# A change to a kernel

A Trainium2 kernel in Tile for eight cores. Each change is traced through the code before it is run; then its result is given, and at the end why.

## The inputs

From the reference program:

~~~python
kernel_name = 'mk_adaln_d1_jaxref_r8_e7967e'
~~~

The reference program's inputs, by name, type and shape, before any split over the cores:

~~~text
L0_attn_x: bfloat16 [4, 512, 256]
L0_attn_W_K: bfloat16 [16, 128, 256]
L0_attn_W_Q: bfloat16 [16, 128, 256]
L0_attn_W_V: bfloat16 [16, 128, 256]
L0_attn_W_O: bfloat16 [256, 2048]
L0_ffn_down_w: bfloat16 [256, 128]
L0_ffn_down_b: bfloat16 [128]
L0_ffn_up_w: bfloat16 [128, 256]
L0_ffn_up_b: bfloat16 [256]
L0_ffn_router_w: bfloat16 [256, 8]
L0_ffn_router_b: bfloat16 [8]
L0_ffn_shared_w1: bfloat16 [128, 128]
L0_ffn_shared_b1: bfloat16 [128]
L0_ffn_shared_w2: bfloat16 [128, 128]
L0_ffn_shared_b2: bfloat16 [128]
L0_ffn_core_w: bfloat16 [256, 256]
L0_ffn_core_b: bfloat16 [256]
L0_ffn_e0_w1: bfloat16 [128, 128]
L0_ffn_e0_b1: bfloat16 [128]
L0_ffn_e0_w2: bfloat16 [128, 128]
L0_ffn_e0_b2: bfloat16 [128]
L0_ffn_e1_w1: bfloat16 [128, 256]
L0_ffn_e1_b1: bfloat16 [256]
L0_ffn_e1_w2: bfloat16 [256, 128]
L0_ffn_e1_b2: bfloat16 [128]
L0_ffn_e2_w1: bfloat16 [128, 384]
L0_ffn_e2_b1: bfloat16 [384]
L0_ffn_e2_w2: bfloat16 [384, 128]
L0_ffn_e2_b2: bfloat16 [128]
L0_ffn_e3_w1: bfloat16 [128, 512]
L0_ffn_e3_b1: bfloat16 [512]
L0_ffn_e3_w2: bfloat16 [512, 128]
L0_ffn_e3_b2: bfloat16 [128]
L0_ffn_e4_w1: bfloat16 [128, 128]
L0_ffn_e4_b1: bfloat16 [128]
L0_ffn_e4_w2: bfloat16 [128, 128]
L0_ffn_e4_b2: bfloat16 [128]
L0_ffn_e5_w1: bfloat16 [128, 256]
L0_ffn_e5_b1: bfloat16 [256]
L0_ffn_e5_w2: bfloat16 [256, 128]
L0_ffn_e5_b2: bfloat16 [128]
L0_ffn_e6_w1: bfloat16 [128, 384]
L0_ffn_e6_b1: bfloat16 [384]
L0_ffn_e6_w2: bfloat16 [384, 128]
L0_ffn_e6_b2: bfloat16 [128]
L0_ffn_e7_w1: bfloat16 [128, 512]
L0_ffn_e7_b1: bfloat16 [512]
L0_ffn_e7_w2: bfloat16 [512, 128]
L0_ffn_e7_b2: bfloat16 [128]
L0_c: bfloat16 [4, 256]
L0_wmod: bfloat16 [256, 1536]
~~~

## The kernel

This version passes the check below. Parts that the changes do not touch are left out, as marked.

~~~python
import math
from contextlib import ExitStack
import concourse.bass as bass
from concourse import mybir
from concourse.kernels.custom_comms.operand import DstId, remote_transfer
from concourse.libnrt import (
    PhysicalAddress,
    get_dma_mask_from_physical,
    logical_to_physical_core_id,
)
BF = mybir.dt.bfloat16
F32 = mybir.dt.float32
F16 = mybir.dt.float16
ACTF = mybir.ActivationFunctionType
ALU = mybir.AluOpType
POOL = mybir.EngineType.Pool
GUARD_ENGINES = (mybir.EngineType.PE, mybir.EngineType.Activation, mybir.EngineType.DVE, mybir.EngineType.Pool)
# ... lines 18 to 20 left out
NH = 8
SCALE = 1.0 / math.sqrt(128.0)
LN_EPS = 1e-05
# ... lines 24 to 33 left out
def _phys(arm, rank):
    base = arm.logical - arm.logical % 8
    return logical_to_physical_core_id(base + rank, arm.node_id_4, trn_type="TRN2")
def _transfer(arm, dst_rank, src, dst, sem):
# ... lines 38 to 40 left out
    return bin(mask).count("1"), remote_transfer(
# ... lines 42 to 45 left out
        dst=dst,
    )
def kernel(tc, ins, outs):
    nc = tc.nc
    out = outs[0]
    I = {k[3:]: v for k, v in ins.items()}
    with ExitStack() as es:
        sb = es.enter_context(tc.tile_pool(name="sb", bufs=1))
        wk = es.enter_context(tc.tile_pool(name="wk", bufs=2))
        wk4 = es.enter_context(tc.tile_pool(name="wk4", bufs=4))
        wk3 = es.enter_context(tc.tile_pool(name="wk3", bufs=3))
        psc = es.enter_context(tc.tile_pool(name="psc", bufs=4, space=bass.MemoryType.PSUM))
        psz = es.enter_context(tc.tile_pool(name="psz", bufs=2, space=bass.MemoryType.PSUM))
        psg = es.enter_context(tc.tile_pool(name="psg", bufs=2, space=bass.MemoryType.PSUM))
        def sc_tile(dt=F32):
            return psc.tile([128, 512 if dt == F32 else 1024], dt, tag="sc", name="sc")
        def z_tile(dt=F32):
            return psz.tile([128, 512], dt, tag="z", name="z")
# ... lines 64 to 69 stand in the diff
        cT = sb.tile([128, 2], BF, name="cT")
        wmod = sb.tile([128, 2, 1536], BF, name="wmod")
        wm = I["wmod"].rearrange("(k p) j -> p k j", p=128)
        for k in range(2):
# ... lines 74 to 105 stand in the diff
                shared_outs=[recv[0][:], recv[1][:], gat[0][:], gat[1][:]],
# ... lines 107 to 138 stand in the diff
                for k in range(2):
                    nc.tensor.matmul(
                        mp[:, i : i + 1],
                        lhsT=wmod[:, k, first + i * 128 : first + (i + 1) * 128],
                        rhs=scb[:, k : k + 1],
                        start=(k == 0),
                        stop=(k == 1),
                    )
            nc.vector.tensor_copy(mcol[:, dst : dst + 2], mp[:, 0:2])
            nc.vector.tensor_scalar(mcol[:, dst + 2 : dst + 4], mp[:, 2:4], 1.0, None, ALU.add)
        wT = {w: sb.tile([128, 2, NH, 128], BF, name=f"wT{w}") for w in "QKV"}
        def vcopy(o, i):
            nc.vector.tensor_copy(o, i)
        def acopy(o, i):
            nc.scalar.copy(o, i)
        def transpose_w(w, h0, tp, copy):
            tv = tp.rearrange("p (c h q) -> p c h q", c=2, h=4)
            for c in range(2):
                for j in range(4):
                    nc.tensor.transpose(tv[:, c, j, :], wnat[w][:, h0 + j, c * 128 : (c + 1) * 128], ident[:])
# ... lines 159 to 166 stand in the diff
            halves = pair(kind)
            for i, w in enumerate("QK"):
                for c in range(2):
                    nc.tensor.matmul(
                        halves[i], lhsT=wT[w][:, c, h, :], rhs=hT[:, c, :], start=(c == 0), stop=(c == 1)
                    )
                (acopy, vcopy)[i](qkT[:, h, i, :], halves[i])
        def project_v(t, kind):
            halves = pair(kind)
            for hg in range(2):
                for c in range(2):
                    nc.tensor.matmul(
                        halves[hg],
                        lhsT=hT[:, c, t * 128 : (t + 1) * 128],
                        rhs=wT["V"][:, c, hg * 4 : hg * 4 + 4, :],
                        start=(c == 0),
                        stop=(c == 1),
                    )
                (acopy, vcopy)[hg](
                    V[:, t, hg * 4 : hg * 4 + 4, 0:128], halves[hg].rearrange("p (b q) -> p b q", q=128)
                )
        def clamp_bc(first, name):
            gp = g_tile()
            for k in range(2):
                nc.tensor.matmul(
# ... lines 192 to 204 stand in the diff
            tp = g_tile(BF)
            tv = tp[:].rearrange("p (h d) -> p h d", h=4)
            for j in range(4):
                for c in range(2):
                    f0 = (hg * 4 + j) * 128
                    nc.tensor.transpose(tv[:, j, c * 128 : (c + 1) * 128], wO[:, c, f0 : f0 + 128], ident[:])
            nc.vector.tensor_tensor(
# ... lines 212 to 219 stand in the diff
            for t in range(4):
                for c in range(2):
# ... lines 222 to 227 stand in the diff
                )
            transpose_w("Q", 4, sc_tile(BF)[:], acopy)
            transpose_w("K", 4, sc_tile(BF)[:], vcopy)
            project_qk(0, "z")
            project_qk(1, "sc")
            project_qk(2, "sc")
            transpose_w("V", 0, g_tile(BF)[:], acopy)
            project_qk(3, "z")
# ... lines 236 to 243 stand in the diff
            transpose_wo(0, ga)
            project_v(1, "z")
            mpz2 = g_tile()
            mod_cols(768, 4, mpz2)
            project_v(2, "sc")
            transpose_wo(1, ga)
            project_v(3, "sc")
        down_w = sb.tile([128, 2, 128], BF, name="down_w")
        nc.sync.dma_start(out=down_w[:], in_=I["ffn_down_w"].rearrange("(c p) l -> p c l", p=128))
        rw = sb.tile([128, 2, 8], BF, name="rw")
        nc.sync.dma_start(out=rw[:], in_=I["ffn_router_w"].rearrange("(c p) l -> p c l", p=128))
        rb = sb.tile([128, 8], BF, name="rb")
        nc.sync.dma_start(
            out=rb[:], in_=I["ffn_router_b"].rearrange("(o e) -> o e", o=1).broadcast_to([128, 8])
# ... lines 258 to 261 left out
        off = [0, 1, 3, 6, 10, 11, 13, 16]
        NCH = 20
        w1 = sb.tile([128, NCH + 1, 128], BF, name="w1")
        w2 = sb.tile([128, NCH + 1, 128], BF, name="w2")
        for e, h in enumerate(HID):
            n = h // 128
            o = off[e]
# ... lines 269 to 271 left out
            nc.sync.dma_start(
                out=w2[:, o : o + n, :], in_=I[f"ffn_e{e}_w2"].rearrange("(n q) l -> q n l", q=128)
            )
        for i, nm in enumerate(("shared_b1", "down_b", "shared_b2")):
            nc.sync.dma_start(
                out=brow[NCH + i : NCH + i + 1, :], in_=I[f"ffn_{nm}"].rearrange("(o p) -> o p", o=1)
            )
        for e, h in enumerate(HID):
            n = h // 128
            nc.sync.dma_start(out=b2[e : e + 1, :], in_=I[f"ffn_e{e}_b2"].rearrange("(o p) -> o p", o=1))
            nc.sync.dma_start(
                out=w1[:, off[e] : off[e] + n, :], in_=I[f"ffn_e{e}_w1"].rearrange("l (n q) -> l n q", q=128)
            )
        nc.sync.dma_start(out=w1[:, NCH, :], in_=I["ffn_shared_w1"][:, :])
        nc.sync.dma_start(out=w2[:, NCH, :], in_=I["ffn_shared_w2"][:, :])
# ... lines 287 to 293 left out
        ones = sb.tile([8, 128], BF, name="ones")
        nc.gpsimd.memset(ones[:], 1.0)
        onec = sb.tile([128, 1], F32, name="onec")
        nc.gpsimd.memset(onec[:], 1.0)
        sel = sb.tile([32, NCH + 1, 128], BF, name="sel")
        nc.gpsimd.memset(sel[:], 1.0)
        nc.gpsimd.affine_select(
            out=sel[:], in_=sel[:], pattern=[[-1, NCH + 1], [0, 128]], compare_op=ALU.is_equal,
            fill=0.0, base=0, channel_multiplier=1,
# ... lines 303 to 306 left out
        rbf = sb.tile([128, 8], F32, name="rbf")
        nc.gpsimd.tensor_tensor(rbf[:], rb[:], costv[:], ALU.add)
        R = [sb.tile([128, NH, 2], F32, name=f"R{p}") for p in range(2)]
        zT = [sb.tile([128, NH, 256], BF, name=f"zT{p}") for p in range(2)]
# ... lines 311 to 314 left out
        def scores(p, g):
            if p == 0:
                for h in (2 * g, 2 * g + 1):
                    s = sc_tile()
# ... lines 319 to 323 left out
                    nc.scalar.activation(pT[:].rearrange("p b q -> p (b q)"), s[:, 0:384], ACTF.Exp, scale=SCALE)
                    nc.gpsimd.affine_select(
                        out=pT[:, 0:3:2, :], in_=pT[:, 0:3:2, :], pattern=[[0, 2], [1, 128]],
                        compare_op=ALU.is_ge, fill=0.0, base=0, channel_multiplier=-1,
                    )
                    ptile[0, h] = pT
            else:
                q = qkT[:, g, 0, :]
                k = qkT[:, g, 1, :]
                s = sc_tile()
                s2 = sc_tile()
# ... lines 335 to 342 left out
                nc.scalar.activation(
                    pT[:, 0:3].rearrange("p b q -> p (b q)"), s[:, 0:384], ACTF.Exp, scale=SCALE
                )
                nc.gpsimd.affine_select(
                    out=pT[:, 0:3:2, :], in_=pT[:, 0:3:2, :], pattern=[[0, 2], [1, 128]],
                    compare_op=ALU.is_ge, fill=0.0, base=0, channel_multiplier=-1,
                )
                nc.scalar.activation(
                    pT[:, 3:7].rearrange("p b q -> p (b q)"), s2[:], ACTF.Exp, scale=SCALE
# ... lines 352 to 354 left out
        def attend(p, h):
            pT = ptile[p, h]
            z = z_tile()
            for t, blocks in enumerate(BLK[p]):
                for i, (j, b) in enumerate(blocks):
                    nc.tensor.matmul(
                        z[:, t * 129 : (t + 1) * 129], lhsT=pT[:, b, :], rhs=V[:, j, h, 0:129],
                        start=(i == 0), stop=(i == len(blocks) - 1),
                    )
            zv = z[:, 0:258].rearrange("p (t q) -> p t q", t=2)
            nc.vector.reciprocal(R[p][:, h, :], zv[:, :, 128])
            if h % 2 == 0:
                znt[p, h // 2] = wk3.tile([128, 2, 2, 128], BF, tag="zn", name="zn")
            nc.vector.tensor_tensor(
                znt[p, h // 2][:, h % 2], zv[:, :, 0:128],
                R[p][:, h, :].unsqueeze(2).broadcast_to([128, 2, 128]), ALU.mult,
            )
        def transpose_z(p, g, copy):
            tp = g_tile(BF)
            tv = tp[:, 0:512].rearrange("p (i t q) -> p i t q", i=2, t=2)
            for i in range(2):
                for t in range(2):
                    nc.tensor.transpose(tv[:, i, t, :], znt[p, g][:, i, t, :], ident[:])
# ... lines 378 to 392 stand in the diff
                    nk = 2 * p + t + 1
                    s = z_tile()
                    n = nk * 128
                    nc.tensor.matmul(
                        s[:, 0:n], lhsT=qkT[:, h, 0, (nk - 1) * 128 : n], rhs=qkT[:, h, 1, 0:n], start=True, stop=True
                    )
                    sf = wk.tile([128, 512], F32, tag="fs", name="fs")
                    vcopy(sf[:, 0:n], s[:, 0:n])
                    nc.gpsimd.affine_select(
                        out=sf[:, n - 128 : n], in_=sf[:, n - 128 : n], pattern=[[-1, 128]],
                        compare_op=ALU.is_ge, fill=-1e30, base=0, channel_multiplier=1,
                    )
                    m = wk.tile([128, 2], F32, tag="fm", name="fm")
                    nc.vector.reduce_max(m[:, 0:1], sf[:, 0:n], axis=mybir.AxisListType.X)
                    nc.vector.tensor_scalar(sf[:, 0:n], sf[:, 0:n], m[:, 0:1], None, ALU.subtract)
                    nc.scalar.activation(sf[:, 0:n], sf[:, 0:n], ACTF.Exp, scale=SCALE)
                    nc.vector.reduce_sum(m[:, 1:2], sf[:, 0:n], axis=mybir.AxisListType.X)
                    nc.vector.reciprocal(m[:, 1:2], m[:, 1:2])
                    pn = wk.tile([128, 512], BF, tag="fp", name="fp")
                    nc.vector.tensor_scalar(pn[:, 0:n], sf[:, 0:n], m[:, 1:2], None, ALU.mult)
                    tp = g_tile(BF)
                    for j in range(nk):
                        nc.tensor.transpose(tp[:, j * 128 : (j + 1) * 128], pn[:, j * 128 : (j + 1) * 128], ident[:])
                    pt = wk.tile([128, 512], BF, tag="ft", name="ft")
                    vcopy(pt[:, 0:n], tp[:, 0:n])
                    z = z_tile()
                    for j in range(nk):
                        nc.tensor.matmul(
                            z[:, 0:128], lhsT=V[:, j, h, 0:128], rhs=pt[:, j * 128 : (j + 1) * 128],
                            start=(j == 0), stop=(j == nk - 1),
# ... lines 423 to 428 stand in the diff
            a = wk.tile([128, 16], F32, tag="ka", name="ka")
            rv = R[p][:].rearrange("p h t -> p (h t)")
            nc.vector.tensor_scalar(a[:], rv, 2.0**-60, None, ALU.is_ge)
            nc.vector.scalar_tensor_tensor(a[:], rv, 2.0**60, a[:], ALU.is_le, ALU.mult)
            ksum[p] = wk.tile([128, 1], F32, tag="kb", name="kb")
            nc.vector.reduce_sum(ksum[p][:], a[:], axis=mybir.AxisListType.X)
        def check_2(p):
            ps = g_tile()
            nc.tensor.matmul(ps[0:1, 0:1], lhsT=ksum[p][:], rhs=onec[:], start=True, stop=True)
            okc[p] = sb.tile([1, 1], mybir.dt.int32, name=f"ok{p}")
            vcopy(okc[p][:], ps[0:1, 0:1])
        def guard(p):
            v = nc.values_load(okc[p][0:1, 0:1], engines=GUARD_ENGINES, min_val=0, max_val=2048)
# ... lines 442 to 444 left out
        def send(p):
            for arm in tc.SwitchCoreId([POOL], n=256):
                me = arm.logical % 8
                oth = 1 - me % 2
                n, tr = _transfer(arm, me ^ 1, at[p][:, oth, :], recv[p][:], cc.sems[p])
                assert n == 16
                cc.remote_dma_fused([tr])
            nc.vector.tensor_tensor(
                xa[p][:], at[p][:, bass.ds(half, 1), :].squeeze(1),
                x_sb[:, bass.ds(half + 2 * p, 1), :].squeeze(1), ALU.add,
            )
        h2T = [sb.tile([128, 2, 128], F16, name=f"h2T{p}") for p in range(2)]
        def tiny(name, n=8, dt=F32):
            return wk.tile([128, n], dt, tag=name, name=name)
        def receive(p):
            cc.wait_inc(cc.sems[p], 16, acquire=[recv[p][:]])
            xf = sb.tile([128, 256], F32, name=f"x1_{p}")
            nc.vector.tensor_tensor(xf[:], xa[p][:], recv[p][:], ALU.add)
            x1[p] = xf
            st = tiny("st", 6)
# ... lines 465 to 473 stand in the diff
            nc.vector.tensor_scalar(h2n[:], xf[:], mv2[:, 0:1], rs[:], ALU.subtract, ALU.mult)
            return h2n
        def norm_t(p, h2n):
            tp = g_tile(F16)
            for c in range(2):
                nc.tensor.transpose(tp[:, c * 128 : (c + 1) * 128], h2n[:, c * 128 : (c + 1) * 128], identh[:])
            for c in range(2):
                nc.vector.tensor_scalar(
                    h2T[p][:, c, :], tp[:, c * 128 : (c + 1) * 128], mcol[:, 6 + c : 7 + c], mcol[:, 4 + c : 5 + c],
                    ALU.mult, ALU.add,
                )
        def route_mm(p):
            dn = g_tile()
            for c in range(2):
# ... lines 488 to 507 stand in the diff
            mr = tiny("mr")
            nc.vector.match_replace(mr[:], t2[:], lg[:], 3e38)
            msk = tiny("msk")
# ... lines 511 to 518 stand in the diff
            ex = tiny("ex")
            nc.vector.scalar_tensor_tensor(ex[:], th[:], 1.0, den[:], ALU.add, ALU.mult)
            ssum = tiny("ssum", 1)
            nc.vector.reduce_sum(ssum[:], ex[:], axis=mybir.AxisListType.X)
# ... lines 523 to 540 stand in the diff
            )
            return hp_
        def hid_main(c0, hp_, gh):
            for j in range(min(4, NCH + 1 - c0)):
                nc.tensor.matmul(
                    hp_[:, j * 128 : (j + 1) * 128], lhsT=w1[:, c0 + j, :], rhs=gh[:],
                    start=False, stop=True, skip_group_check=True,
                )
        def hid_act(c0, hp_, hid):
            n = min(4, NCH + 1 - c0)
            nc.scalar.activation(
# ... lines 552 to 571 stand in the diff
                gy[:, 4 * i : 4 * i + 4, :], yp[i][:].rearrange("p (e l) -> p e l", e=4),
                gate[:, 4 * i : 4 * i + 4].unsqueeze(2).broadcast_to([128, 4, 128]), ALU.mult,
            )
        def y_shared(hid, gy):
            ys = g_tile()
            nc.tensor.matmul(ys[:, 0:128], lhsT=hid[:, NCH, :], rhs=w2[:, NCH, :], start=True, stop=True)
            nc.scalar.copy(gy[:, 8, :], ys[:, 0:128])
        def core_mm(gx):
            fo = g_tile()
            nc.tensor.matmul(fo[:, 0:256], lhsT=ones[0:1, :], rhs=obg[:], start=True, stop=False)
# ... lines 582 to 590 stand in the diff
            nc.tensor.matmul(fo[:, 0:256], lhsT=yT[:], rhs=upg[:], start=False, stop=True)
            res = sb.tile([128, 256], BF, name=f"res{p}")
            nc.vector.tensor_tensor(res[:], fo[:, 0:256], x1[p][:], ALU.add)
            return res
        def gather(p, res, queues):
            for arm in tc.SwitchCoreId([POOL], n=256):
                me = arm.logical % 8
                n, tr = _transfer(arm, 0, res[:], gat[p][:, me, :], cc.sems[2 + p])
                cc.remote_dma_fused([tr])
                if me == 0:
                    tot = sum(
                        bin(get_dma_mask_from_physical(_phys(arm, r), arm.pa.phys)).count("1") for r in range(8)
                    )
                    cc.wait_inc(cc.sems[2 + p], tot, acquire=[gat[p][:]])
            ov = out[:, :, :].rearrange("b (f h p) d -> p b f h d", f=2, h=2)
            for hh in range(2):
                queues[hh].dma_start(
                    out=ov[:, :, p, hh, :], in_=gat[p][:].rearrange("p (b h) d -> p b h d", h=2)[:, :, hh, :]
                )
        upg = sb.tile([128, 256], BF, name="upg")
        nc.gpsimd.tensor_tensor(upg[:], up_w[:], gb[:], ALU.mult)
        coreg = sb.tile([128, 2, 256], BF, name="coreg")
        for c in range(2):
            nc.gpsimd.tensor_tensor(coreg[:, c, :], core_w[:, c, :], gb[:], ALU.mult)
        ob = sb.tile([1, 256], F32, name="ob")
        nc.gpsimd.tensor_tensor(ob[:], obr[:, 0, :], obr[:, 1, :], ALU.add)
        obg = sb.tile([1, 256], BF, name="obg")
        nc.gpsimd.tensor_tensor(obg[:], ob[:], gb[0:1, :], ALU.mult)
        nc.gpsimd.tensor_scalar(w2[:, NCH, :], w2[:, NCH, :], 0.1, None, ALU.mult)
        bcol = sb.tile([128, 40], F32, name="bcol")
        gb1 = sb.tile([128, NCH], BF, name="gb1")
        dTn = sb.tile([128, 8], BF, name="dTn")
# ... lines 623 to 629 stand in the diff
            nc.tensor.transpose(bp[:, 32:40], b2[:], ident[0:8, 0:8])
            nc.vector.tensor_copy(bcol[:], bp[:, 0:40])
        def const_mm():
            dps = g_tile()
            for e, h in enumerate(HID):
                n = h // 128
                for j in range(n):
                    nc.tensor.matmul(
                        dps[:, e : e + 1], lhsT=w2[:, off[e] + j, :], rhs=gb1[:, off[e] + j : off[e] + j + 1],
                        start=(j == 0), stop=(j == n - 1),
                    )
            nc.vector.tensor_scalar(dTn[:], dps[:, 0:8], -1.0, None, ALU.mult)
            nc.vector.tensor_tensor(csum[:], bcol[:, 32:40], dps[:, 0:8], ALU.add)
# ... lines 643 to 654 stand in the diff
            for g in range(4):
                attend(0, 2 * g)
                attend(0, 2 * g + 1)
                if g < 2:
                    scores(0, g + 2)
# ... lines 660 to 673 stand in the diff
            transpose_z(1, 0, vcopy)
            guard(0)
            send(0)
            attend(1, 3)
            scores(1, 5)
            bias_cols()
            attend(1, 4)
            scores(1, 6)
            transpose_z(1, 1, vcopy)
            attend(1, 5)
# ... lines 684 to 759 stand in the diff
~~~

## The check

Each version is built for the chip and then run in the instruction-level simulator with its race detector on. The run must end, and the outputs must be finite and agree with the reference within bounds. A version can fail by a data race, a semaphore race, a deadlock, NaN or inf, wrong values, a read of memory that it has not written, or a refusal by the build. The simulator fills memory that was never written with NaN and refuses most reads of bytes that still belong to an earlier tile. Tile gives a tile its slot at its first write; tiles of one tag take their slots in the order in which the code first writes them, while other ready work may be reordered; a deadlock over slots is found when the kernel is built.

## Change 1, to the kernel above

~~~diff
--- before.py
+++ after.py
@@ -64,6 +64,7 @@
         def g_tile(dt=F32):
             return psg.tile([128, 512 if dt == F32 else 1024], dt, tag="g", name="g")
         x_sb = sb.tile([128, 4, 256], BF, name="x_sb")
+        E = mybir.EngineType
         xs = I["attn_x"][0].rearrange("(t p) d -> p t d", p=128)
         for t in (0, 2):
             nc.sync.dma_start(out=x_sb[:, t : t + 2], in_=xs[:, t : t + 2])
@@ -74,32 +75,63 @@
             nc.scalar.dma_start(
                 out=cT[:, k : k + 1], in_=I["c"][0:1, k * 128 : (k + 1) * 128].rearrange("o p -> p o")
             )
-        nc.scalar.dma_start(out=wmod[:, :, 0:512], in_=wm[:, :, 0:512])
         wnat = {w: sb.tile([128, NH, 256], BF, name=f"w{w}") for w in "QKV"}
         for h0 in (0, 4):
             for w in "QK":
                 src = I[f"attn_W_{w}"].rearrange("h p d -> p h d")
                 nc.sync.dma_start(out=wnat[w][:, h0 : h0 + 4], in_=src[:, h0 : h0 + 4])
+            if h0 == 0:
+                nc.sync.dma_start(out=wmod[:, :, 0:512], in_=wm[:, :, 0:512])
         nc.sync.dma_start(out=wnat["V"][:], in_=I["attn_W_V"].rearrange("h p d -> p h d"))
+        nc.sync.dma_start(out=wmod[:, :, 512:1536], in_=wm[:, :, 512:1536])
         wO = sb.tile([128, 2, 1024], BF, name="wO")
         nc.sync.dma_start(out=wO[:], in_=I["attn_W_O"].rearrange("(c p) f -> p c f", p=128))
-        nc.sync.dma_start(out=wmod[:, :, 512:1536], in_=wm[:, :, 512:1536])
-        ident = sb.tile([128, 128], BF, name="ident")
-        nc.gpsimd.memset(ident[:], 1.0)
-        nc.gpsimd.affine_select(
-            out=ident[:], in_=ident[:], pattern=[[-1, 128]], compare_op=ALU.is_equal,
-            fill=0.0, base=0, channel_multiplier=1,
-        )
-        mhalf = sb.tile([128, 4], F32, name="mhalf")
-        nc.vector.memset(mhalf[:], -0.5)
-        warm = sb.tile([128, 4], F32, name="warm")
-        nc.scalar.activation(warm[:], mhalf[:], ACTF.Exp)
-        identh = sb.tile([128, 128], F16, name="identh")
-        nc.gpsimd.tensor_copy(identh[:], ident[:])
         recv = [sb.tile([128, 256], BF, name=f"recv{p}") for p in range(2)]
         gat = [sb.tile([128, 8, 256], BF, name=f"gat{p}") for p in range(2)]
-        for p in range(2):
-            nc.vector.memset(gat[p][:], 0.0)
+        ident = sb.tile([128, 128], BF, name="ident")
+        identh = sb.tile([128, 128], F16, name="identh")
+        mhalf = sb.tile([128, 4], F32, name="mhalf")
+        warm = sb.tile([128, 4], F32, name="warm")
+        V = sb.tile([128, 4, NH, 132], BF, name="V")
+        mv = sb.tile([128, 4, 2], F32, name="mv")
+        rstd = sb.tile([128, 4], F32, name="rstd")
+        hn = sb.tile([128, 4, 256], F16, name="hn")
+        cf = sb.tile([128, 2], F32, name="cf")
+        sc_f = sb.tile([128, 2], F32, name="sc_f")
+        scb = sb.tile([128, 2], BF, name="scb")
+        scbc = sb.tile([128, 2, 128], BF, name="scbc")
+        def rstd_of(mv, n, dst):
+            nc.vector.tensor_scalar(dst, mv, LN_EPS, None, ALU.add)
+            nc.gpsimd.tensor_tensor(dst, dst, mhalf[:, 0:n], ALU.pow)
+        with tc.manual_schedule(engines={E.DVE, E.Pool, E.Activation}):
+            nc.vector.memset(mhalf[:], -0.5)
+            nc.gpsimd.memset(ident[:], 1.0)
+            nc.gpsimd.affine_select(
+                out=ident[:], in_=ident[:], pattern=[[-1, 128]], compare_op=ALU.is_equal,
+                fill=0.0, base=0, channel_multiplier=1,
+            )
+            nc.gpsimd.tensor_copy(identh[:], ident[:])
+            nc.gpsimd.memset(V[:, :, :, 128:129], 1.0)
+            nc.scalar.activation(warm[:], mhalf[:], ACTF.Exp)
+            for p in range(2):
+                nc.vector.memset(gat[p][:], 0.0)
+            for t in range(4):
+                st = wk.tile([128, 6], F32, tag="st", name="st")
+                nc.vector.bn_stats(st[:], x_sb[:, t, :])
+                nc.vector.bn_aggr(mv[:, t, :], st[:])
+                if t % 2:
+                    rstd_of(mv[:, t - 1 : t + 1, 1], 2, rstd[:, t - 1 : t + 1])
+            nc.scalar.activation(cf[:], cT[:], ACTF.Exp, scale=-1.0)
+            nc.vector.tensor_scalar(cf[:], cf[:], 1.0, None, ALU.add)
+            nc.vector.reciprocal(cf[:], cf[:])
+            for t in range(4):
+                nc.vector.tensor_scalar(
+                    hn[:, t, :], x_sb[:, t, :], mv[:, t, 0:1], rstd[:, t : t + 1], ALU.subtract, ALU.mult
+                )
+                if t == 1:
+                    nc.vector.tensor_tensor(sc_f[:], cf[:], cT[:], ALU.mult)
+                    nc.vector.tensor_copy(scb[:], sc_f[:])
+            nc.vector.tensor_copy(scbc[:], sc_f[:].unsqueeze(2).broadcast_to([128, 2, 128]))
         cc = es.enter_context(
             tc.collective(
                 replica_groups=[list(range(8))],
@@ -107,32 +139,6 @@
                 sems=4,
             )
         )
-        def rstd_of(mv, n, dst):
-            nc.vector.tensor_scalar(dst, mv, LN_EPS, None, ALU.add)
-            nc.gpsimd.tensor_tensor(dst, dst, mhalf[:, 0:n], ALU.pow)
-        mv = sb.tile([128, 4, 2], F32, name="mv")
-        rstd = sb.tile([128, 4], F32, name="rstd")
-        hn = sb.tile([128, 4, 256], F16, name="hn")
-        for t in range(4):
-            st = wk.tile([128, 6], F32, tag="st", name="st")
-            nc.vector.bn_stats(st[:], x_sb[:, t, :])
-            nc.vector.bn_aggr(mv[:, t, :], st[:])
-            if t % 2:
-                rstd_of(mv[:, t - 1 : t + 1, 1], 2, rstd[:, t - 1 : t + 1])
-        for t in range(4):
-            nc.vector.tensor_scalar(
-                hn[:, t, :], x_sb[:, t, :], mv[:, t, 0:1], rstd[:, t : t + 1], ALU.subtract, ALU.mult
-            )
-        cf = sb.tile([128, 2], F32, name="cf")
-        nc.scalar.activation(cf[:], cT[:], ACTF.Exp, scale=-1.0)
-        nc.vector.tensor_scalar(cf[:], cf[:], 1.0, None, ALU.add)
-        nc.vector.reciprocal(cf[:], cf[:])
-        sc_f = sb.tile([128, 2], F32, name="sc_f")
-        nc.vector.tensor_tensor(sc_f[:], cf[:], cT[:], ALU.mult)
-        scb = sb.tile([128, 2], BF, name="scb")
-        nc.vector.tensor_copy(scb[:], sc_f[:])
-        scbc = sb.tile([128, 2, 128], BF, name="scbc")
-        nc.vector.tensor_copy(scbc[:], sc_f[:].unsqueeze(2).broadcast_to([128, 2, 128]))
         mcol = sb.tile([128, 8], F32, name="mcol")
         def mod_cols(first, dst, mp):
             for i in range(4):
@@ -159,8 +165,6 @@
             copy(wT[w][:, :, h0 : h0 + 4, :], tv)
         hT = sb.tile([128, 2, 512], F16, name="hT")
         qkT = sb.tile([128, NH, 2, 512], BF, name="qkT")
-        V = sb.tile([128, 4, NH, 132], BF, name="V")
-        nc.gpsimd.memset(V[:, :, :, 128:129], 1.0)
         def pair(kind):
             return [sc_tile()[:], sc_tile()[:]] if kind == "sc" else [z_tile()[:], z_tile()[:]]
         def project_qk(h, kind):
@@ -192,13 +196,15 @@
                     gp[:, 0:256], lhsT=scbc[:, k, :], rhs=wmod[:, k, first : first + 256],
                     start=(k == 0), stop=(k == 1),
                 )
+            gs = wk.tile([128, 256], F32, tag="gs", name="gs")
             sgn = wk.tile([128, 256], F32, tag="sgn", name="sgn")
-            mag = wk.tile([128, 256], F32, tag="mag", name="mag")
             g = sb.tile([128, 256], F32, name=name)
-            nc.vector.tensor_scalar(sgn[:], gp[:, 0:256], 0.0, 2.0, ALU.is_ge, ALU.mult)
-            nc.vector.scalar_tensor_tensor(mag[:], sgn[:], -1.0, gp[:, 0:256], ALU.add, ALU.mult)
-            nc.vector.tensor_scalar(mag[:], mag[:], 0.25, None, ALU.max)
-            nc.vector.scalar_tensor_tensor(g[:], sgn[:], -1.0, mag[:], ALU.add, ALU.mult)
+            nc.scalar.copy(gs[:], gp[:, 0:256])
+            nc.gpsimd.tensor_scalar(sgn[:], gs[:], 0.0, 2.0, ALU.is_ge, ALU.mult)
+            nc.gpsimd.tensor_scalar(sgn[:], sgn[:], -1.0, None, ALU.add)
+            nc.gpsimd.tensor_tensor(gs[:], sgn[:], gs[:], ALU.mult)
+            nc.gpsimd.tensor_scalar(gs[:], gs[:], 0.25, None, ALU.max)
+            nc.gpsimd.tensor_tensor(g[:], sgn[:], gs[:], ALU.mult)
             return g
         wOT = sb.tile([128, NH, 256], BF, name="wOT")
         def transpose_wo(hg, ga):
@@ -212,8 +218,6 @@
                 wOT[:, hg * 4 : hg * 4 + 4, :], tv, ga[:].unsqueeze(1).broadcast_to([128, 4, 256]), ALU.mult
             )
         with tc.manual_schedule(engines={mybir.EngineType.PE}):
-            mpz = z_tile()
-            mod_cols(0, 0, mpz)
             transpose_w("Q", 0, sc_tile(BF)[:], acopy)
             transpose_w("K", 0, sc_tile(BF)[:], acopy)
             tph = [g_tile(F16), g_tile(F16)]
@@ -222,6 +226,7 @@
                     nc.tensor.transpose(
                         tph[c][:, t * 128 : (t + 1) * 128], hn[:, t, c * 128 : (c + 1) * 128], identh[:]
                     )
+            mod_cols(0, 0, z_tile())
             for c in range(2):
                 nc.vector.tensor_scalar(
                     hT[:, c, :], tph[c][:, 0:512], mcol[:, 2 + c : 3 + c], mcol[:, c : c + 1], ALU.mult, ALU.add
@@ -236,8 +241,8 @@
             project_qk(4, "sc")
             transpose_w("V", 4, g_tile(BF)[:], vcopy)
             project_qk(5, "sc")
+            ga = clamp_bc(512, "ga")
             project_qk(6, "z")
-            ga = clamp_bc(512, "ga")
             project_qk(7, "sc")
             gb = clamp_bc(1280, "gb")
             project_v(0, "sc")
@@ -378,15 +383,19 @@
             copy(zT[p][:, 2 * g : 2 * g + 2, :], tp[:, 0:512].rearrange("p (i q) -> p i q", i=2))
         x1 = [None, None]
         at = [sb.tile([128, 2, 256], BF, name=f"at{p}") for p in range(2)]
+        def w_o_tile(p, t):
+            ps = g_tile()
+            for h in range(NH):
+                nc.tensor.matmul(
+                    ps[:, 0:256], lhsT=zT[p][:, h, t * 128 : (t + 1) * 128], rhs=wOT[:, h, :],
+                    start=(h == 0), stop=(h == NH - 1),
+                )
+            return ps
+        def w_o_copy(p, t, ps):
+            vcopy(at[p][:, t, :], ps[:, 0:256])
         def w_o(p):
             for t in range(2):
-                ps = g_tile()
-                for h in range(NH):
-                    nc.tensor.matmul(
-                        ps[:, 0:256], lhsT=zT[p][:, h, t * 128 : (t + 1) * 128], rhs=wOT[:, h, :],
-                        start=(h == 0), stop=(h == NH - 1),
-                    )
-                vcopy(at[p][:, t, :], ps[:, 0:256])
+                w_o_copy(p, t, w_o_tile(p, t))
         def exact_attention(p):
             for h in range(NH):
                 for t in range(2):
@@ -423,6 +432,8 @@
                         )
                     vcopy(zT[p][:, h, t * 128 : (t + 1) * 128], z[:, 0:128])
             w_o(p)
+            if p == 1:
+                nc.scalar.activation(warm[:], warm[:], ACTF.Gelu)
         okc = [None, None]
         ksum = [None, None]
         def check_1(p):
@@ -465,9 +476,11 @@
             nc.vector.bn_stats(st[:], xf[:])
             mv2 = tiny("mv2", 2)
             nc.vector.bn_aggr(mv2[:], st[:])
+            return mv2
+        def receive_rs(mv2):
             rs = tiny("rs", 1)
             rstd_of(mv2[:, 1:2], 1, rs[:])
-            return mv2, rs
+            return rs
         def receive_b(p, mv2, rs):
             xf = x1[p]
             h2n = tiny("h2n", 256, F16)
@@ -488,20 +501,18 @@
                 nc.tensor.matmul(dn[:, 0:128], lhsT=down_w[:, c, :], rhs=h2T[p][:, c, :], start=(c == 0), stop=(c == 1))
             for c in range(2):
                 nc.tensor.matmul(dn[:, 128:136], lhsT=h2T[p][:, c, :], rhs=rw[:, c, :], start=(c == 0), stop=(c == 1))
-            return dn
+            lg = tiny("lg")
+            nc.vector.tensor_tensor(lg[:], dn[:, 128:136], rbf[:], ALU.add)
+            return dn, lg
         def route_act(p, dn):
             gh = tiny("gh", 128, BF)
             nc.scalar.activation(gh[:], dn[:, 0:128], ACTF.Gelu, bias=bcol[:, NCH + 1 : NCH + 2])
             return gh
-        def route_1(p, dn):
-            lg = tiny("lg")
-            nc.vector.tensor_tensor(lg[:], dn[:, 128:136], rbf[:], ALU.add)
+        def route_1(lg):
             top = tiny("top")
             nc.vector.max(top[:], lg[:])
             dd = tiny("dd")
             nc.vector.tensor_scalar(dd[:], top[:], top[:, 0:1], None, ALU.subtract)
-            th = tiny("th")
-            nc.scalar.activation(th[:], dd[:], ACTF.Tanh, scale=0.5)
             t2 = tiny("t2")
             nc.vector.memset(t2[:], -3e38)
             nc.vector.tensor_copy(t2[:, 0:2], top[:, 0:2])
@@ -511,8 +522,12 @@
             nc.vector.tensor_scalar(msk[:], mr[:], 3e38, 0.5, ALU.is_equal, ALU.mult)
             sg = tiny("sg")
             nc.vector.tensor_scalar(sg[:], lg[:], top[:, 0:1], 2.0, ALU.is_ge, ALU.mult)
-            return th, msk, sg
-        def route_2(p, th, msk, sg):
+            return dd, msk, sg
+        def route_th(dd):
+            th = tiny("th")
+            nc.scalar.activation(th[:], dd[:], ACTF.Tanh, scale=0.5)
+            return th
+        def route_2(th):
             den = tiny("den")
             nc.vector.tensor_scalar(den[:], th[:], -1.0, 1.0, ALU.mult, ALU.add)
             nc.vector.reciprocal(den[:], den[:])
@@ -523,18 +538,20 @@
             nc.vector.reciprocal(ssum[:], ssum[:])
             dp = tiny("dp", 1)
             nc.vector.scalar_tensor_tensor(dp[:], ex[:, 1:2], -1.0, ssum[:], ALU.add, ALU.mult)
+            return dp
+        def route_tq(dp):
             tq = tiny("tq", 1)
             nc.scalar.activation(tq[:], dp[:], ACTF.Tanh, scale=-0.5)
             return tq
-        def route_3(p, tq, msk, sg):
+        def route_3(tq, msk, sg):
             gt = tiny("gt")
             nc.vector.tensor_scalar(gt[:], sg[:], -1.0, tq[:], ALU.add, ALU.mult)
-            gate = tiny("gate")
+            gate = tiny("gate", 8, F16)
             nc.vector.scalar_tensor_tensor(gate[:], gt[:], 1.0, msk[:], ALU.add, ALU.mult)
             return gate
         def hid_bias(c0):
             m = min(4, NCH + 1 - c0)
-            hp_ = sc_tile()
+            hp_ = z_tile() if c0 >= 16 else sc_tile()
             nc.tensor.matmul(
                 hp_[:, 0 : m * 128], lhsT=brow[:], rhs=sel[:, c0 : c0 + m, :],
                 start=True, stop=False, skip_group_check=True,
@@ -552,20 +569,14 @@
                 hid[:, c0 : c0 + n, :].rearrange("p a b -> p (a b)"), hp_[:, 0 : n * 128], ACTF.Gelu
             )
         def y_start():
-            yp = [z_tile(), z_tile()]
-            for i in range(2):
-                nc.tensor.matmul(
-                    yp[i][:], lhsT=ones[:], rhs=negD[:, 4 * i : 4 * i + 4, :], start=True, stop=False,
-                    skip_group_check=True,
-                )
-            return yp
+            return [z_tile(), z_tile()]
         def y_mm(i, yp, hid):
             for e in range(4 * i, 4 * i + 4):
                 n = HID[e] // 128
                 for j in range(n):
                     nc.tensor.matmul(
                         yp[i][:, (e % 4) * 128 : (e % 4 + 1) * 128], lhsT=hid[:, off[e] + j, :],
-                        rhs=w2[:, off[e] + j, :], start=False, stop=(j == n - 1), skip_group_check=True,
+                        rhs=w2[:, off[e] + j, :], start=(j == 0), stop=(j == n - 1),
                     )
         def y_gate(i, yp, gy, gate):
             nc.vector.tensor_tensor(
@@ -582,9 +593,18 @@
             for c in range(2):
                 nc.tensor.matmul(fo[:, 0:256], lhsT=gx[:, c, :], rhs=coreg[:, c, :], start=False, stop=False)
             return fo
-        def y_sum(tp, gy, es, first, last):
+        def gate_t(gate):
+            tp = g_tile(F16)
+            nc.tensor.transpose(tp[0:8, 0:128], gate[:], identh[:])
+            gT = wk.tile([8, 128], F16, tag="gT", name="gT")
+            nc.vector.tensor_copy(gT[:], tp[0:8, 0:128])
+            return gT
+        def y_sum(tp, gy, gT, es, first, last):
             for e in es:
-                nc.tensor.matmul(tp[:, 0:128], lhsT=gy[:, e, :], rhs=ident[:], start=(e == first), stop=(e == last))
+                if e == 9:
+                    nc.tensor.matmul(tp[:, 0:128], lhsT=negD[:], rhs=gT[:], start=(e == first), stop=(e == last))
+                else:
+                    nc.tensor.matmul(tp[:, 0:128], lhsT=gy[:, e, :], rhs=ident[:], start=(e == first), stop=(e == last))
         def y_up(p, tp, fo):
             yT = tiny("yT", 128, BF)
             nc.vector.tensor_scalar(yT[:], tp[:, 0:128], ct2[:], None, ALU.add)
@@ -623,7 +643,7 @@
         csum = sb.tile([128, 8], F32, name="csum")
         ct = sb.tile([128, 1], F32, name="ct")
         ct2 = sb.tile([128, 1], F32, name="ct2")
-        negD = sb.tile([8, 8, 128], BF, name="negD")
+        negD = sb.tile([8, 128], BF, name="negD")
         def bias_cols():
             bp = g_tile(BF)
             nc.tensor.transpose(bp[:, 0:32], brow[:], ident[0:32, 0:32])
@@ -643,12 +663,9 @@
         def const_finish():
             dp2 = g_tile(BF)
             nc.tensor.transpose(dp2[0:8, 0:128], dTn[:], ident[:])
-            nc.vector.tensor_tensor(
-                negD[:], sel[0:8, 0:8, :], dp2[0:8, 0:128].unsqueeze(1).broadcast_to([8, 8, 128]), ALU.mult
-            )
+            nc.vector.tensor_copy(negD[:], dp2[0:8, 0:128])
             nc.vector.reduce_sum(ct[:], csum[:], axis=mybir.AxisListType.X)
             nc.vector.scalar_tensor_tensor(ct2[:], bcol[:, NCH + 2 : NCH + 3], 0.1, ct[:], ALU.mult, ALU.add)
-        E = mybir.EngineType
         with tc.manual_schedule(engines={E.PE, E.Activation, E.DVE, E.Pool}):
             scores(0, 0)
             scores(0, 1)
@@ -660,14 +677,14 @@
                 else:
                     scores(1, g - 2)
                 if g:
-                    transpose_z(0, g - 1, acopy)
+                    transpose_z(0, g - 1, vcopy)
             attend(1, 0)
             check_1(0)
             scores(1, 2)
-            transpose_z(0, 3, acopy)
-            check_2(0)
+            transpose_z(0, 3, vcopy)
             attend(1, 1)
             scores(1, 3)
+            check_2(0)
             w_o(0)
             attend(1, 2)
             scores(1, 4)
@@ -684,76 +701,97 @@
             scores(1, 7)
             n0 = receive(0)
             attend(1, 6)
+            rs0 = receive_rs(n0)
             transpose_z(1, 2, vcopy)
-            h2n = receive_b(0, *n0)
             nc.scalar.activation(gb1[:], bcol[:, 0:NCH], ACTF.Gelu)
             attend(1, 7)
+            bs = [hid_bias(c0) for c0 in (0, 4, 8, 12)]
+            transpose_z(1, 3, vcopy)
             check_1(1)
+            h2n = receive_b(0, n0, rs0)
+            ps0 = w_o_tile(1, 0)
             norm_t(0, h2n)
-            bs = [hid_bias(c0) for c0 in (20, 0, 4, 8)]
-            transpose_z(1, 3, vcopy)
-            check_2(1)
-            dn = route_mm(0)
-            gh = route_act(0, dn)
-            r = route_1(0, dn)
+            w_o_copy(1, 0, ps0)
+            ps1 = w_o_tile(1, 1)
+            dn, lg = route_mm(0)
             gx = wk.tile([128, 2, 128], BF, tag="gx", name="gx")
             nc.scalar.activation(gx[:], h2T[0][:], ACTF.Gelu)
-            w_o(1)
-            tq = route_2(0, *r)
+            gh = route_act(0, dn)
+            w_o_copy(1, 1, ps1)
+            check_2(1)
+            hid = wk.tile([128, NCH + 1, 128], BF, tag="hid", name="hid")
+            gy = wk.tile([128, 9, 128], BF, tag="gy", name="gy")
+            hid_main(0, bs[0], gh)
+            hid_main(4, bs[1], gh)
             guard(1)
             send(1)
-            hid = wk.tile([128, NCH + 1, 128], BF, tag="hid", name="hid")
-            gy = wk.tile([128, 9, 128], BF, tag="gy", name="gy")
-            for c0, b in zip((20, 0, 4, 8), bs):
-                hid_main(c0, b, gh)
-                hid_act(c0, b, hid)
-            const_mm()
-            gate = route_3(0, tq, *r[1:])
-            const_finish()
-            for c0 in (12, 16):
+            r = route_1(lg)
+            hid_act(0, bs[0], hid)
+            hid_act(4, bs[1], hid)
+            hid_main(8, bs[2], gh)
+            hid_act(8, bs[2], hid)
+            th = route_th(r[0])
+            dp = route_2(th)
+            hid_main(12, bs[3], gh)
+            hid_act(12, bs[3], hid)
+            for c0 in (16, 20):
                 b = hid_bias(c0)
                 hid_main(c0, b, gh)
                 hid_act(c0, b, hid)
+            tq = route_tq(dp)
+            const_mm()
+            gate = route_3(tq, *r[1:])
+            const_finish()
             yp = y_start()
             y_shared(hid, gy)
             y_mm(0, yp, hid)
+            y_mm(1, yp, hid)
+            n1 = receive(1)
+            rs1 = receive_rs(n1)
             y_gate(0, yp, gy, gate)
-            n1 = receive(1)
-            y_mm(1, yp, hid)
-            fo = core_mm(gx)
+            h2n = receive_b(1, n1, rs1)
+            gT = gate_t(gate)
             y_gate(1, yp, gy, gate)
-            h2n = receive_b(1, *n1)
-            ytp = g_tile()
-            y_sum(ytp, gy, (8, 0, 1, 2, 3, 4, 5, 6, 7), 8, 7)
-            res = y_up(0, ytp, fo)
-            bs = [hid_bias(c0) for c0 in (20, 0, 4, 8)]
+            bs = [hid_bias(c0) for c0 in (0, 4, 8, 12)]
             norm_t(1, h2n)
-            dn = route_mm(1)
+            gx1 = wk.tile([128, 2, 128], BF, tag="gx", name="gx")
+            nc.scalar.activation(gx1[:], h2T[1][:], ACTF.Gelu)
+            dn, lg = route_mm(1)
             gh = route_act(1, dn)
-            r = route_1(1, dn)
-            gather(0, res, (nc.sync, nc.sync))
+            bs = [hid_bias(c0) for c0 in (16, 20)] + bs
+            r = route_1(lg)
             hid1 = wk.tile([128, NCH + 1, 128], BF, tag="hid", name="hid")
             gy1 = wk.tile([128, 9, 128], BF, tag="gy", name="gy")
-            for c0, b in zip((20, 0, 4, 8), bs):
-                hid_main(c0, b, gh)
-                hid_act(c0, b, hid1)
-            tq = route_2(1, *r)
+            hid_main(16, bs[0], gh)
+            hid_act(16, bs[0], hid1)
+            hid_main(20, bs[1], gh)
+            hid_act(20, bs[1], hid1)
+            hid_main(0, bs[2], gh)
+            hid_act(0, bs[2], hid1)
+            th = route_th(r[0])
+            hid_main(4, bs[3], gh)
+            hid_act(4, bs[3], hid1)
+            dp = route_2(th)
+            hid_main(8, bs[4], gh)
+            hid_act(8, bs[4], hid1)
+            tq = route_tq(dp)
+            hid_main(12, bs[5], gh)
+            hid_act(12, bs[5], hid1)
+            gate = route_3(tq, *r[1:])
+            fo = core_mm(gx)
+            ytp = g_tile()
+            y_sum(ytp, gy, gT, (8, 9, 0, 1, 2, 3, 4, 5, 6, 7), 8, 7)
+            res = y_up(0, ytp, fo)
+            gather(0, res, (nc.sync, nc.sync))
             yp = y_start()
-            for c0 in (12, 16):
-                b = hid_bias(c0)
-                hid_main(c0, b, gh)
-                hid_act(c0, b, hid1)
-            gate = route_3(1, tq, *r[1:])
             y_shared(hid1, gy1)
+            gT = gate_t(gate)
             y_mm(0, yp, hid1)
             y_gate(0, yp, gy1, gate)
-            gx = wk.tile([128, 2, 128], BF, tag="gx", name="gx")
-            nc.scalar.activation(gx[:], h2T[1][:], ACTF.Gelu)
             y_mm(1, yp, hid1)
-            fo = core_mm(gx)
+            y_gate(1, yp, gy1, gate)
+            fo = core_mm(gx1)
             ytp = g_tile()
-            y_sum(ytp, gy1, (8, 0, 1, 2, 3), 8, 7)
-            y_gate(1, yp, gy1, gate)
-            y_sum(ytp, gy1, (4, 5, 6, 7), 8, 7)
+            y_sum(ytp, gy1, gT, (8, 9, 0, 1, 2, 3, 4, 5, 6, 7), 8, 7)
             res = y_up(1, ytp, fo)
             gather(1, res, (nc.sync, nc.scalar))
~~~

### Trace

1. Hunks in diff order.
- `E` moves up.
- `wmod` loads go to the sync queue.
- Constants, norm statistics and silu enter a manual region on DVE, Pool and Activation; `V`, `mv`, `rstd`, `hn`, `cf`, `scb` and `scbc` are created earlier.
- `clamp_bc` evacuates through ACT, then works on Pool (tag `gs` replaces `mag`).
- `mod_cols(0, 0, ...)` follows the hn transposes, and `ga` precedes `project_qk(6)`.
- `w_o` splits into tile and copy; `exact_attention(1)` gains a Gelu on `warm`.
- `receive`, `route_1` and `route_2` split; `lg` moves into `route_mm`; `gate` becomes F16.
- `hid_bias` takes z tiles for c0 >= 16.
- `y_mm` starts its own groups; `negD` becomes [8,128] and enters through `gate_t` and `y_sum` (e == 9).
- The main order is rewritten.

2. First manual region: can the engines wait in a circle? DVE writes `mhalf`, then `gat`, then the statistics. ACT's `warm` needs only `mhalf`. Pool runs ident, identh, the V column, then the two pows. DVE's `cf` add waits for ACT's Exp, which needs `cT` and has only `warm` in front of it. DVE's `hn` at t=0 waits for Pool's pow, which waits for DVE's eps add, issued earlier. `sc_f` at t == 1 follows the reciprocal of `cf`. Every edge points to something earlier in code order, so there is no circle. `st` has 2 slots for 4 tiles, and each is read by its `bn_aggr` at once.

3. Names and moved reads: `rstd_of` uses `mhalf`, written by the first memset. `scb` is written before `mod_cols`, and `scbc` before `clamp_bc`. `wmod[:, :, 0:512]` and `512:1536` are still both loaded, by sync. `V` columns 128 are set before attention, and columns 0:128 come from `project_v`. Nothing loses its writer.

4. `clamp_bc` legality: Pool may not touch PSUM. `nc.scalar.copy(gs[:], gp[:, 0:256])` is the only PSUM read; the Pool operands are all SBUF F32. Values: sgn = 2·(g>=0) − 1, gs = |g|, max 0.25, g = sgn·gs. This is the same formula as before. `gs` and `mag` are the same size, so space is neutral there.

5. PE region order: sc tiles go to Q and K, two g tiles to `tph`, then a z tile to `mod_cols`. The `hT` writes need `mcol` from that z tile, and nothing PE does before it needs `hT`. The next g tile (`transpose_w("V", 0, ...)`) waits for `hT` to consume `tph`; that is already traced before `project_qk(0, "z")`. Clean.

6. g slots (2) up to guard(1). The order is tp(1,2), tp(1,3), ps0, norm tp, ps1, dn, check ps. ps0 needs tp(1,2) freed, by a vcopy earlier on DVE. The norm tp needs tp(1,3), likewise. ps1 and dn need ps0 and the norm tp; DVE runs norm's tensor_scalars, then `w_o_copy(1, 0, ps0)`, before it reaches `lg`, so both come free. The check ps needs ps1, released by `w_o_copy(1, 1, ps1)`, or dn, released by `lg` and `route_act`. All stand before `check_2(1)`. Does dn stay pinned through guard(1), where exact attention wants g tiles? `lg` is now taken in `route_mm`, and `route_act` is before the guard, so dn is finished.

7. sc and z slots in the first half. `bs` for c0 = 0, 4, 8, 12 takes all four sc slots, and the scores(1,6) and scores(1,7) Exps before it free them. Exact attention under guard(1) uses only z and g tiles; z is empty, because 16 and 20 come later. Its added Gelu writes `warm`, which ACT filled at the start. `at[1]` is written by both copies before the guard, may be rewritten inside it, and is then sent by `send(1)`. Right order.

8. Second z sequence: 16, 20, then yp0, yp1, then 16, 20 of phase 1, then yp0, yp1. The first yp waits for `hid_act(16)` and `hid_act(20)`, earlier on ACT. Phase 1's `hid_bias(16)` and `hid_bias(20)` wait for `y_gate(0)` and `y_gate(1)`. DVE reaches `y_gate(1)` after the gT copy, whose transpose PE issues before. Satisfied. Phase 1's four sc tiles wait for phase 0's hid_acts, long issued. The prepended list gives bs[0]=16, bs[1]=20, bs[2]=0, bs[3]=4, bs[4]=8, bs[5]=12; the hid_main calls use 16, 20, 0, 4, 8, 12 with those indices. They match.

9. Later g sequence: dps, dp2, ys, gate tp, norm tp, dn, fo, ytp, ys, gate tp, fo, ytp. `fo` stays open until `y_up`, with only `ytp` beside it, so two slots suffice. dn is read by `lg` and `route_act` before `fo`. The second ys needs fo or ytp released, and both are read in `y_up(0, ytp, fo)`, which is earlier. No deadlock.

10. Does `start=(j == 0)` in `y_mm` damage neighbours in the bank? The Trainium skill's PSUM page says a first matmul clears bits over the whole bank, not data. For e=0 all its j finish before e=1 starts; e=1 clears the bits of columns 0:128, and nothing accumulates there again. The sum stays. Each of the four column blocks gets its own start, so no stale base is added.

11. Does the -D term survive? Before, yp held y_e + negD_e and was scaled by gate. Now `tp[l, token]` gets Σ_e negD[e,l]·gT[e,token] from `lhsT=negD[:]` [8,128] and `rhs=gT[:]` [8,128]: contraction 8, output 128x128, the same orientation as `lhsT=gy, rhs=ident`. e=9 stands in both y_sum tuples, between the start at 8 and the stop at 7. BF against F16 already occurs in `wT` with `hT`. `gate_t` transposes F16 with `identh` into an F16 tile and copies rows 0:8 only, all of them written. F16 rounding of a gate in [0,1] is small. `negD` is written in `const_finish`, before the first y_sum.

12. wk tags with 2 slots across phases: `gx` and `gx1`, `gy` and `gy1`, `hid` and `hid1`, `gT` twice, `gate` twice. Phase 0's `gx` and `gT` are read late, after their phase 1 counterpart or neighbour begins, yet only two of each ever exist. The second gT is created after y_sum(0). No overwrite.

13. Cross-core order: `gather(0)` now follows `receive(1)`. Peers need only `send(1)`, which every core issues before `receive(1)`. Only core 0 waits in gather, and no core waits on it afterwards. Sems 0 to 3 remain separate per purpose. No cycle, and no shared count.

14. Weighing: space shrinks (`negD`). The riskiest new access is the negD·gT product in `y_sum`, closed by `nc.vector.tensor_copy(negD[:], dp2[0:8, 0:128])` and the gT copy, both ahead of it. Next is the PSUM slot order, which steps 6 to 9 found acyclic. Lines left out, such as the rest of `guard`, are not judged. The forecast is a pass.

Verdict before the run: it passes the check (chance of passing: 86 in 100).

### Result

The version passed the check.

## Why change 1 passed

A near version deadlocked:

~~~text
concourse.bass_interp.DeadlockException: Deadlock detected!
Tile g_1642 (needed by I-1626, BassTileConditionalBlock from kernel.py::453) is waiting for a slot of tag 'g' (without tag= or offset=, a tile's tag is its name) of pool 'psg' (bufs=2); only 1 of that tag's slots is held (by g_1589), but this control-flow block can't start until as many are free as its body uses.
If the tiles on a line above must be live at the same time, raise bufs= for their tag or give some of them another tag.
Core 0, ins I-2080, BassTileSwitchBlock from kernel.py::457 deadlocked waiting for instruction I-2068, InstTensorCopy from kernel.py::157 to complete in instruction I-2080
[cut]
~~~

From that version to this one:

~~~diff
--- before.py
+++ after.py
@@ -502,12 +502,12 @@
             for c in range(2):
                 nc.tensor.matmul(dn[:, 128:136], lhsT=h2T[p][:, c, :], rhs=rw[:, c, :], start=(c == 0), stop=(c == 1))
-            return dn
+            lg = tiny("lg")
+            nc.vector.tensor_tensor(lg[:], dn[:, 128:136], rbf[:], ALU.add)
+            return dn, lg
         def route_act(p, dn):
             gh = tiny("gh", 128, BF)
             nc.scalar.activation(gh[:], dn[:, 0:128], ACTF.Gelu, bias=bcol[:, NCH + 1 : NCH + 2])
             return gh
-        def route_1(p, dn):
-            lg = tiny("lg")
-            nc.vector.tensor_tensor(lg[:], dn[:, 128:136], rbf[:], ALU.add)
+        def route_1(lg):
             top = tiny("top")
             nc.vector.max(top[:], lg[:])
@@ -714,5 +714,5 @@
             w_o_copy(1, 0, ps0)
             ps1 = w_o_tile(1, 1)
-            dn = route_mm(0)
+            dn, lg = route_mm(0)
             gx = wk.tile([128, 2, 128], BF, tag="gx", name="gx")
             nc.scalar.activation(gx[:], h2T[0][:], ACTF.Gelu)
@@ -726,5 +726,5 @@
             guard(1)
             send(1)
-            r = route_1(0, dn)
+            r = route_1(lg)
             hid_act(0, bs[0], hid)
             hid_act(4, bs[1], hid)
@@ -757,8 +757,8 @@
             gx1 = wk.tile([128, 2, 128], BF, tag="gx", name="gx")
             nc.scalar.activation(gx1[:], h2T[1][:], ACTF.Gelu)
-            dn = route_mm(1)
+            dn, lg = route_mm(1)
             gh = route_act(1, dn)
             bs = [hid_bias(c0) for c0 in (16, 20)] + bs
-            r = route_1(1, dn)
+            r = route_1(lg)
             hid1 = wk.tile([128, NCH + 1, 128], BF, tag="hid", name="hid")
             gy1 = wk.tile([128, 9, 128], BF, tag="gy", name="gy")
~~~

The version was easiest to break at `guard(1)`, a conditional block. The message states the deciding rule: such a block cannot start until as many slots of a tag are free as its body uses. Tag `g` has two slots (`bufs=2`).

In the near version `route_mm(0)` returned only `dn`. The add reading `dn[:, 128:136]` stood in `route_1(0, dn)`, written after `guard(1)` and `send(1)`. The region schedules DVE manually, so that add could not move ahead of the block. `dn` therefore kept a slot until after a block that needed it free. The message reports one slot held by g_1589, which by the diff can only be `dn`, while g_1642, needed by the block, waits for a slot. The switch block after it is stuck behind it.

The passing version places `nc.vector.tensor_tensor(lg[:], dn[:, 128:136], rbf[:], ALU.add)` inside `route_mm`. `route_act`, the other reader of `dn`, and `vcopy(okc[p][:], ps[0:1, 0:1])` also precede the guard, so both slots are free. The `r = route_1(lg)` left after the guard reads only SBUF.

In the kernel before the change, `r = route_1(0, dn)` stood ahead of `guard(1)`, which protected it there. The near build gave no program.

On a chip. No chip run of this version is shown, and a pass in the simulator leaves that open.

The trace in hindsight. Step 6 decided it: it asked whether dn stays "pinned through guard(1)" and closed that with `lg` taken in `route_mm` and `route_act` before the guard. It did not state that the block needs its slots free at entry; the message supplies that.

Step 13 is false twice. "`gather(0)` now follows `receive(1)`": it already did, since `n1 = receive(1)` preceded `gather(0, res, ...)` in the old order. "Only core 0 waits in gather": `cc.wait_inc` executes nothing there; later reads of `gat` wait for the count, and at the join the other arms are padded up to the largest. The conclusion survives.

Steps 6 and 7 assume the guard's body, left out, is `exact_attention`. The pass settles the slot order and the negD·gT product in the simulator.

To carry over. When a change delays the reader of a PSUM tile, check whether a conditional block now stands between the tile's write and its last read, and whether the block's body needs that tag's slots free before it can start.
